# A change to a kernel

A Trainium2 kernel in raw Bass. Each change is traced through the code before it is run; then its result is given, and at the end why.

## The inputs

From the reference program:

~~~python
kernel_name = 'mk_adaln_attn_ffn_d1_seqx_r4_ed4c62'
~~~

The reference program's inputs, by name, type and shape:

~~~text
x: float32 [128, 64, 1024]
itok_B_0_15: int32 [128]
L0_cond_weights: float32 [16, 64, 64]
L0_attn_Wqkv: float32 [1024, 768]
L0_attn_bqkv: float32 [768]
L0_attn_Wo: float32 [256, 1024]
L0_attn_bo: float32 [1024]
L0_cond2_weight: float32 [16, 1024, 1024]
L0_ffn_W: float32 [1024, 1024]
L0_ffn_b: float32 [1024]
L0_ffn_A: float32 [64, 1024]
L0_ffn_B: float32 [1024, 64]
L0_ffn_gate_w: float32 [4, 1024]
L0_ffn_gate_b: float32 [4]
~~~

## The kernel

This version passes the check below. Parts that the changes do not touch are left out, as marked.

~~~python
from contextlib import ExitStack
import concourse.bass as bass
from concourse import mybir
F32, F16, I32 = mybir.dt.float32, mybir.dt.float16, mybir.dt.int32
ALU = mybir.AluOpType
ACT = mybir.ActivationFunctionType
AX = mybir.AxisListType
P = 128
S = 64
T = 1024
K = T // P
DH = 256
NC = 16
R = 64
RANKS = (8, 16, 32, 64)
G4 = len(RANKS)
RG = R + G4
BT = K * S
PT2 = 2 * BT
GR = 2 * PT2
RING = 4
PART = 2
STAGE = 2
UNIT = PART * T
TS = 4
PIECES = ((0, T), (T, T + T // 2), (T + T // 2, 2 * T))
NPC = len(PIECES)
SX = 16.0
SZ = 4.0
SC = 16.0
SW = 256.0
SP = 256.0
SU = 32.0
SO = SZ * SU
SQ = SZ * SC
EXP_SCALE = 1.0 / (SQ * SQ * DH ** 0.5)
MASKED = -1.0e30
B_QK, B_V, B_O, B_F, NBIAS = 0, 4, 6, 14, 22
def wait(eng, sem, i, a, b):
    if isinstance(i, int):
        if a * i + b > 0:
            eng.wait_ge(sem, a * i + b)
    else:
        assert a + b > 0, "the first looped step would wait for nothing: peel it"
        eng.wait_ge(sem, a * i + b)
def build(nc, NB, x_in, ids_in, wc_in, wqkv_in, wo_in, w2_in, w_in, ag_in, bl_in, bias_in, gb_in, out, x1, ws):
    NP = NB // 2
    GA = NP // 2
    IA = GA // 2
    NSL, GB, IB = NP, GA, IA
    assert GA % RING == 0 and NB <= P
    HALF, NLOAD = NB // 2, NC + 1
    UNITS_A, UNITS = NC * TS, NC * TS + K // PART
    assert UNITS_A == NP
    FA = 8 * GA
    ctx = ExitStack()
    with ctx:
        def sb(name, shape, dt):
            return ctx.enter_context(nc.sbuf_tensor(name, shape, dt))
        def sem(name):
            return ctx.enter_context(nc.semaphore(name))
# ... lines 62 to 70 left out
        NQ = 3 * DH
# ... lines 72 to 75 left out
        wo_h = wa[:, o0:o0 + 2 * T].rearrange("p (k n) -> p k n", k=2)
        wo_l = wa[:, o0 + 2 * T:o0 + 4 * T].rearrange("p (k n) -> p k n", k=2)
        ag = sb("ag", [P, K, 2 * RG], F16)
        bl_h = sb("bl_h", [P, T], F16)
        bl_l = sb("bl_l", [P, T], F16)
        xs = sb("xs", [P, 2, K, 2 * P], F16)
        zh_flat = sb("zh", [P, 2 * NQ], F16)
        zl_flat = sb("zl", [P, 2 * NQ], F16)
        zh = zh_flat[:, :].rearrange("p (r n) -> p r n", r=2)
        zl = zl_flat[:, :].rearrange("p (r n) -> p r n", r=2)
        qkh = sb("qkh", [P, 4, P], F16)
        qkl = sb("qkl", [P, 4, P], F16)
        wcf = sb("wcf", [P, 4, 2 * P], F32)
        wch = sb("wch", [P, 2, 2 * P], F16)
        wcl = sb("wcl", [P, 2, 2 * P], F16)
        sm = sb("sm", [P, P], F32)
# ... lines 92 to 94 left out
        pth = sb("pth", [P, P], F16)
        ptl = sb("ptl", [P, P], F16)
        uh = sb("uh", [P, P], F16)
        ul = sb("ul", [P, P], F16)
        oh = sb("oh", [P, 2, 2, 2 * P], F16)
        ol = sb("ol", [P, 2, 2, 2 * P], F16)
        tt = zh_flat[:, 0:8 * P].bitcast(F32).rearrange("p (r m n) -> p r m n", r=2, m=2)
        yf = zl_flat[:, 0:8 * P].bitcast(F32).rearrange("p (r m n) -> p r m n", r=2, m=2)
        y_flat = sb("y", [P, 8 * K * P], F16)
        yhl = y_flat[:, :].rearrange("p (r k n) -> p r k n", r=2, k=K)
        yh, yl = yhl[:, :, :, 0:2 * P], yhl[:, :, :, 2 * P:4 * P]
        gt = sb("gt", [P, RG], F32)
        gs = sb("gs", [P, 2, RG], F32)
        gb = sb("gb", [P, 2, G4], F32)
# ... lines 109 to 122 left out
        bias = sb("bias", [P, NBIAS], F32)
        biasq = sb("biasq", [P, 6], F32)
# ... lines 125 to 129 left out
        def carve(rows_, n):
            taken[0] += n
            assert taken[0] <= 2 * K * P
            return scratch[0:rows_, taken[0] - n:taken[0]]
# ... lines 134 to 153 left out
        E_, CNT, ONE, UPTO, USED = (per_c[:, n:n + 1] for n in range(5))
        START = [per_c[:, 5 + n:6 + n] for n in range(2)]
        VALID = [per_c[:, 7 + n:8 + n] for n in range(2)]
        KEY = [per_c[:, 9 + n:10 + n] for n in range(2)]
        AT = [per_c[:, 11 + n:12 + n] for n in range(2)]
        late = sb("late", [1, 2], F32)
        order = sb("order", [1, NB + NSL + 3 * NLOAD + 2], I32)
        SRC, NEED, COND, STREAM, AFTER = 0, NB, NB + NSL, NB + NSL + NLOAD, NB + NSL + 2 * NLOAD
        BEGIN = AFTER + NLOAD
        S_OWN, S_SLOT, S_COUNT, S_UPTO, S_KEYS, S_ROWKEYS, S_SEGMENTS = 3, 10, 11, 12, 23, 24, 40
        bank = [ctx.enter_context(nc.psum_tensor(f"bank{n}", [P, 512], F32)) for n in range(8)]
        zps = [[bank[0], bank[1]], [bank[2], bank[3]]]
        qkps, chps, wops = bank[4], bank[5], [bank[6], bank[7]]
        c2ps, fps, gps, trps = bank[0:4], [bank[4], bank[5]], bank[6], bank[7]
        mtps = trps[:, 0:P].bitcast(F16)
        s_ids, s_bias, s_gb = sem("ids_loaded"), sem("biases_loaded"), sem("gate_bias_loaded")
        s_x_first = sem("x_of_pair_0_loaded")
        s_unit = [sem(f"weight_unit_{n}_loaded") for n in ("even", "odd")]
        s_wuh, s_wul = sem("unit_piece_hi"), sem("unit_piece_lo")
        s_us = [sem(f"weight_unit_{n}_stored") for n in ("even", "odd")]
        s_pt = [sem(f"condition_part{t}_loaded") for t in range(TS)]
        s_wh, s_wl = sem("weight_hi_made"), sem("weight_lo_made")
        s_cst, s_pm0, s_zero = sem("constants_made"), sem("pool_memsets"), sem("zeros_made")
        s_bq = sem("scaled_biases")
        s_sort, s_sp = sem("sort_step"), sem("sort_products")
        s_order = sem("order_ready")
        s_x, s_slots = [sem("x_even_loaded"), sem("x_odd_loaded")], sem("first_slots_loaded")
        s_st = [sem("x1_even_stored"), sem("x1_odd_stored")]
        s_last = sem("x1_last_stored")
        s_out = [sem("out_even_stored"), sem("out_odd_stored")]
        s_wc = [sem(f"mix{n}_loaded") for n in range(4)]
        s_xh, s_xl = sem("x_hi"), sem("x_lo")
        s_z, s_zh, s_zl = sem("z_done"), sem("z_hi"), sem("z_lo")
        s_wch, s_wcl = sem("mix_hi"), sem("mix_lo")
        s_qk, s_qkh, s_qkl = sem("qk_done"), sem("qk_hi"), sem("qk_lo")
# ... lines 189 to 194 left out
        s_f, s_ft, s_res = sem("out_chunk_done"), sem("residual_biased"), sem("out_chunk_residual")
# ... lines 196 to 210 left out
                               wo_h[:, k, c], wo_l[:, k, c]))
        chunks.append((ag_in.rearrange("p (k n) -> p k n", k=K), late_f[:, 0:K * RG].rearrange("p (k n) -> p k n", k=K),
                       ag[:, :, 0:RG], ag[:, :, RG:2 * RG]))
        chunks.append((bl_in, late_f[:, T:2 * T], bl_h[:, :], bl_l[:, :]))
        NCH = len(chunks)
        s_chunk = [sem(f"chunk{n}_loaded") for n in range(NCH)]
        def unit_halves(q, final):
            if final is not None:
                return [wf[:, h * K * T + final * UNIT:h * K * T + (final + 1) * UNIT] for h in range(2)]
            return [split_w[:, q % 2, h, :] for h in range(2)]
        def group_cols(g, lo=0, n=GR):
            return xr[:, bass.ds((g % RING) * GR + lo, n)]
        def batch_view(i, q, b):
            v = group_cols(2 * i + q // 2, (q % 2) * PT2 + b * BT, BT)
            return v.rearrange("p (k s) -> p k s", k=K)
        def split_view(q, b, half):
            return xs[:, q % 2, :, half * P + b * S:half * P + (b + 1) * S]
        def chunk_view(g, m):
            return group_cols(g).rearrange("p (b k s) -> p b k s", b=4, k=K)[:, :, m, :]
        def group_before(i, u):
            if u == 1:
                return i, 0
            return None if isinstance(i, int) and i == 0 else (i - 1, 1)
        def out_share(q, n, last):
            if last and q >= 2:
                return [] if q == 2 else [2 * n, 2 * n + 1]
            return [4 * (q % 2) + n]
        def x_ready(eng, i, q, phase_b):
            u = (q // 2) % 2
            n = q // 4
            if phase_b and isinstance(i, int) and i == 0 and q < 2:
                eng.wait_ge(s_slots, 64)
            elif phase_b:
                wait(eng, s_x[u], i, 64, 16 * IA + 64 * (n + u))
            elif isinstance(i, int) and i == 0 and q == 0:
                eng.wait_ge(s_x_first, 16)
            else:
                wait(eng, s_x[u], i, 16, 16 * (n + 1))
        block = ctx.enter_context(nc.Block())
        @block.sync
        def _(sp):
            def load_x(i, u):
                sp.dma_start(group_cols(2 * i + u), x_in[bass.ds(2 * i + u, 1), :, :].rearrange("a p n -> (a p) n")
                             ).then_inc(s_x[u], 16)
            def load_mix(i, q):
                n = q % 4
                wait(sp, s_wcl, i, 4, q - 3)
                sp.sem_inc(s_turn_sp, 1)
                for b in range(2):
                    e = sp.value_load(idr_i[0:1, bass.ds(8 * i + 2 * q + b, 1)], min_val=0, max_val=NC - 1)
                    dst = wcf[b * S:(b + 1) * S, n, :].rearrange("p (t d) -> p t d", t=2)[:, :, b * S:(b + 1) * S]
                    src = wc_in[bass.ds(e, 1), :, :, :].rearrange("a c t d -> (a c) t d")
                    sp.dma_start(dst, src).then_inc(s_wc[n], 16)
            def load_chunk(n):
                src, dst, _, _ = chunks[n]
                sp.dma_start(dst, src).then_inc(s_chunk[n], 16)
            def store_x1(i, u):
                wait(sp, s_res, i, 16, 8 * (u + 1))
                sp.sem_inc(s_turn_sp, 1)
                sp.dma_start(x1[bass.ds(4 * (2 * i + u), 4), :, :].rearrange("b p n -> p b n"),
                             group_cols(2 * i + u).rearrange("p (b n) -> p b n", b=4)).then_inc(s_st[u], 16)
            def load_unit(i, q):
                if isinstance(i, int) and 4 * i + q >= UNITS_A:
                    n = 4 * i + q - UNITS_A
                    src = w_in[:, n * UNIT:(n + 1) * UNIT]
                else:
                    src = w2_in[bass.ds(i, 1), :, q * UNIT:(q + 1) * UNIT].rearrange("a p n -> (a p) n")
                sp.dma_start(stage[:, q % 2, :], src).then_inc(s_unit[q % 2], 16)
            def store_unit(i, q):
                dst = ws[bass.ds(i, 1), :, q, :, :].rearrange("a p h n -> (a p) h n")
                sp.dma_start(dst, split_w[:, q % 2, :, :]).then_inc(s_us[q % 2], 16)
            def unit_turn(i, q, load=True):
                wait(sp, s_wul, i, 4 * NPC, NPC * (q - 1))
                sp.sem_inc(s_turn_sp, 1)
                if q < 2:
                    store_unit(i - 1, q + 2)
                else:
                    store_unit(i, q - 2)
                if load:
                    load_unit(i, q)
            def batches(i, u):
                return [sp.value_load(order[0:1, bass.ds(SRC + 4 * (2 * i + u) + b, 1)], min_val=0, max_val=NB - 1)
                        for b in range(4)]
            sp.dma_start(idr_i[:, :], ids_in.to_broadcast([P, NB])).then_inc(s_ids, 16)
            sp.dma_start(idc_i[0:NB, :], ids_in.rearrange("a b -> b a")).then_inc(s_ids, 16)
            sp.dma_start(group_cols(0, 0, PT2), x_in[0, :, 0:PT2]).then_inc(s_x_first, 16)
            for n in range(2):
                load_chunk(n)
            sp.dma_start(bias[:, :], bias_in).then_inc(s_bias, 16)
            for n in range(2, 5):
                load_chunk(n)
            sp.dma_start(group_cols(0, PT2, PT2), x_in[0, :, PT2:GR]).then_inc(s_x[0], 16)
            sp.wait_ge(s_ids, 32)
            sp.wait_ge(s_zero, 1)
            load_chunk(5)
            load_mix(0, 0)
            for n in range(6, K):
                load_chunk(n)
            load_mix(0, 1)
            for n in range(2):
                sp.sem_inc(s_us[n], 16)
            load_unit(0, 0)
            load_x(0, 1)
            load_unit(0, 1)
            for n in range(K, NCH):
# ... lines 316 to 318 left out
            def body(i, first=False, last=False):
                for u in range(2):
                    if not last:
                        wait(sp, s_st[u], i, 16, 0)
                        sp.sem_inc(s_turn_sp, 1)
                        wait(sp, s_x[u], i, 16, 16)
                        sp.sem_inc(s_turn_sp, 1)
                        load_x(i + 1, u)
# ... lines 327 to 353 left out
            def load_slots(i, u, rs):
                for b, r in enumerate(rs):
                    sp.dma_start(group_cols(2 * i + u, b * BT, BT),
                                 x1[bass.ds(r, 1), :, :].rearrange("a p n -> (a p) n")).then_inc(s_x[u], 16)
            def store_out(i, u):
                rs = batches(i, u)
                wait(sp, s_res, i, 16, FA + 8 * (u + 1))
                sp.sem_inc(s_turn_sp, 1)
                for b, r in enumerate(rs):
                    sp.dma_start(out[bass.ds(r, 1), :, :].rearrange("a p n -> (a p) n"),
                                 group_cols(2 * i + u, b * BT, BT)).then_inc(s_out[u], 16)
# ... lines 365 to 371 left out
            def body_b(i, first=False, last=False):
                for u in range(2):
                    if not last:
                        rs = batches(i + 1, u)
                        wait(sp, s_out[u], i, 64, 0)
                        sp.sem_inc(s_turn_sp, 1)
                        wait(sp, s_x[u], i, 64, 16 * IA + 64 * u)
                        sp.sem_inc(s_turn_sp, 1)
                        load_slots(i + 1, u, rs)
                    if u == 1:
                        store_out(i, 0)
                    elif not first:
                        store_out(i - 1, 1)
            body_b(0, first=True)
            with sp.Fori(1, IB - 1) as i:
                body_b(i)
            body_b(IB - 1, last=True)
            store_out(IB - 1, 1)
            for u in range(2):
                sp.wait_ge(s_out[u], 64 * IB)
        @block.gpsimd
        def _(pool):
            pool.memset(ident[:, :], 0.0).then_inc(s_pm0, 1)
            pool.memset(ones[:, :], 1.0).then_inc(s_pm0, 1)
            pool.memset(ONE, 1.0).then_inc(s_pm0, 1)
            pool.iota(cols[:, 0:1], pattern=[[0, 1]], base=0, channel_multiplier=1,
                      allow_small_or_imprecise_dtypes=True).then_inc(s_cst, 1)
            pool.iota(iota_e[:, :], pattern=[[1, NC]], base=0, channel_multiplier=0,
                      allow_small_or_imprecise_dtypes=True).then_inc(s_cst, 1)
            pool.iota(iota_s[:, :], pattern=[[1, NB]], base=0, channel_multiplier=0,
                      allow_small_or_imprecise_dtypes=True).then_inc(s_cst, 1)
            pool.iota(E_, pattern=[[0, 1]], base=0, channel_multiplier=1,
                      allow_small_or_imprecise_dtypes=True).then_inc(s_cst, 1)
            pool.wait_ge(s_pm0, 3)
            pool.affine_select(out=lower[:, :], in_=ones[:, 0:NB], compare_op=ALU.is_gt, fill=0.0, base=0,
# ... lines 407 to 419 left out
            def link(ins):
                done[0] += 1
                ins.then_inc(s_sort, 1)
                pool.wait_ge(s_sort, done[0])
# ... lines 424 to 472 left out
            PACE = 8
# ... lines 474 to 513 left out
        def _(act):
            Copy, Iden = ACT.Copy, ACT.Identity
            def x_hi(i, q, phase_b=False):
                x_ready(act, i, q, phase_b)
                for b in range(2):
                    last = nc.scalar.activation(split_view(q, b, 0), batch_view(i, q, b), Copy, scale=SX)
                last.then_inc(s_xh, 1)
            def mix_hi(i, q):
                wait(act, s_wc[q % 4], i, 32, 32 * (q // 4 + 1))
                wait(act, s_u, i, 4, q - 1)
                nc.scalar.activation(wch[:, q % 2, :], wcf[:, q % 4, :], Copy, scale=SC).then_inc(s_wch, 1)
            def chunk_hi(n):
                _, src, hi, _ = chunks[n]
                act.wait_ge(s_chunk[n], 16)
                nc.scalar.activation(hi, src, Copy, scale=SW).then_inc(s_wh, 1)
            x_hi(0, 0)
            for n in range(K):
                chunk_hi(n)
                if n == 5:
                    mix_hi(0, 0)
                if n == 6:
                    x_hi(0, 1)
            def unit_hi(i, q, pieces, final=None):
                for c in pieces:
                    if c == 0:
                        wait(act, s_unit[q % 2], i, 32, 16 * (q // 2) + 16)
                        if final is None:
                            wait(act, s_us[q % 2], i, 32, 16 * (q // 2))
                    lo, hi = PIECES[c]
                    nc.scalar.activation(unit_halves(q, final)[0][:, lo:hi], stage[:, q % 2, lo:hi], Copy,
                                         scale=SW).then_inc(s_wuh, 1)
            def out_chunks(i, u, ms, phase_b=False):
                n0 = FA if phase_b else 0
                b0 = B_F if phase_b else B_O
                for m in ms:
                    x_ready(act, i, 2 * u + 1, phase_b)
                    split = (NP if phase_b else 0) + 2 * u + 2
                    wait(act, s_xl, i, 4, split)
                    ring = chunk_view(2 * i + u, m)
                    nc.scalar.activation(ring, ring, Iden, bias=bias[:, b0 + m:b0 + m + 1]).then_inc(s_ft, 1)
            def z_hi(i, q):
                wait(act, s_z, i, 4, q + 1)
                for h in range(2):
                    e = nc.scalar.activation(zh[:, q % 2, h * 384:(h + 1) * 384], zps[q % 2][h][:, 0:384], Copy,
                                             scale=SZ / (SX * SW))
                e.then_inc(s_zh, 1)
            def a_step(i, q, last=False):
                u, j = q // 2, q % 2
                before = group_before(i, u)
                def oo(n):
                    if before:
                        out_chunks(*before, out_share(q, n, last))
                    elif n % 2 == 1:
                        chunk_hi(K + 2 * q + n // 2)
                end = last and q == 3
                if end:
                    oo(0)
                else:
                    unit_hi(i, q, (0, 1))
                wait(act, s_qk, i, 4, q + 1)
                for c in range(4):
                    e = nc.scalar.activation(qkh[:, c, :], qkps[:, c * P:(c + 1) * P], Iden, bias=biasq[:, c:c + 1])
                e.then_inc(s_qkh, 1)
                if not end:
                    mix_hi(i, q + 1)
                unit_hi(i, q, (0,) if end else (2,))
                oo(1 if end else 0)
                wait(act, s_sm, i, 4, q + 1)
                nc.scalar.activation(ex[:, :], sm[:, :], ACT.Exp, bias=soft[:, 0:1], scale=-1.0,
                                     accum_out=soft[:, 1:2]).then_inc(s_e, 1)
                if not (last and q >= 2):
                    x_hi(i, q + 2)
                oo(2 if end else 1)
                wait(act, s_t, i, 4, q + 1)
                nc.scalar.copy(pth[:, :], chps[:, 0:P]).then_inc(s_pth, 1)
                if end:
                    unit_hi(i, q, (1,))
                oo(3 if end else 2)
                wait(act, s_u, i, 4, q + 1)
                nc.scalar.activation(uh[:, :], chps[:, 0:P], Copy, scale=SU / (SC * SP)).then_inc(s_uh, 1)
                if end:
                    unit_hi(i, q, (2,))
                else:
                    z_hi(i, q + 1)
                    oo(3)
                wait(act, s_o, i, 4, q + 1)
                for c in range(2):
                    e = nc.scalar.activation(oh[:, u, c, j * P:(j + 1) * P], chps[:, c * P:(c + 1) * P], Iden,
                                             bias=biasq[:, 4 + c:5 + c])
                e.then_inc(s_oh, 1)
            def a_body(i, last=False):
                for q in range(4):
                    a_step(i, q, last)
# ... lines 607 to 617 left out
            def y_set(i, q, t):
                wait(act, s_c2, i, 16, 4 * q + t + 1 + TS)
                wait(act, s_yf, i, 16, 4 * q + t - 1)
                src = c2ps[t][:, :].rearrange("p (m h n) -> p m h n", m=2, h=2)
                nc.scalar.activation(tt[:, t % 2, :, :], src[:, :, 1, :], Copy, scale=1.0 / SW).then_inc(s_tt, 1)
                wait(act, s_yf, i, 16, 4 * q + t + 1)
                nc.scalar.copy(yh[:, q // 2, 2 * t:2 * t + 2, (q % 2) * P:(q % 2 + 1) * P], yf[:, t % 2, :, :]
                               ).then_inc(s_yh, 1)
            def gate_copy(i, q):
                wait(act, s_g, i, 4, q + 1)
                wait(act, s_gs, i, 4, q)
                nc.scalar.copy(gt[:, :], gps[:, RG:2 * RG]).then_inc(s_gt, 1)
            def gate_exp(i, u):
                wait(act, s_dd, i, 2, u + 1)
                nc.scalar.activation(ee[:, :, :], dd[:, :, :], ACT.Exp).then_inc(s_ee, 1)
            def middle_copy(i, u):
                wait(act, s_mt, i, 2, u + 1)
                nc.scalar.copy(mT[:, :], mtps).then_inc(s_mT, 1)
# ... lines 636 to 664 left out
            def b_body(i, first=False, last=False):
                for q in range(4):
                    b_step(i, q, first, last)
# ... lines 668 to 677 left out
        def _(dve):
# ... lines 679 to 684 left out
            def link(ins):
                done[0] += 1
                ins.then_inc(s_sort, 1)
                dve.wait_ge(s_sort, done[0])
            def dve_copy(n, dst, src):
                dve.wait_ge(s_sp, n)
                return v.tensor_copy(dst, src)
# ... lines 692 to 707 left out
            def unit_lo(i, q, pieces, final=None):
                for c in pieces:
                    wait(dve, s_wuh, i, 4 * NPC, NPC * q + c + 1)
                    lo, hi = PIECES[c]
                    high, low = unit_halves(q, final)
                    v.scalar_tensor_tensor(out=low[:, lo:hi], in0=stage[:, q % 2, lo:hi], scalar=SW,
                                           in1=high[:, lo:hi], op0=ALU.mult, op1=ALU.subtract).then_inc(s_wul, 1)
            def x_lo(i, q, b, phase_b=False):
                x_ready(dve, i, q, phase_b)
                wait(dve, s_xh, i, 4, (NP if phase_b else 0) + q + 1)
                e = v.scalar_tensor_tensor(out=split_view(q, b, 1), in0=batch_view(i, q, b), scalar=SX,
                                           in1=split_view(q, b, 0), op0=ALU.mult, op1=ALU.subtract)
                if b == 1:
                    e.then_inc(s_xl, 1)
            def mix_lo(i, q):
                wait(dve, s_wch, i, 4, q + 1)
                v.scalar_tensor_tensor(out=wcl[:, q % 2, :], in0=wcf[:, q % 4, :], scalar=SC, in1=wch[:, q % 2, :],
                                       op0=ALU.mult, op1=ALU.subtract).then_inc(s_wcl, 1)
            def chunk_lo(n):
                _, src, hi, lo = chunks[n]
                dve.wait_ge(s_wh, n + 1)
                v.scalar_tensor_tensor(out=lo, in0=src, scalar=SW, in1=hi, op0=ALU.mult,
                                       op1=ALU.subtract).then_inc(s_wl, 1)
            link(dve_copy(1, CNT, trps[0:NC, 0:1]))
            for b in range(2):
                x_lo(0, 0, b)
            for n in range(K):
                chunk_lo(n)
                if n == 0:
                    link(dve_copy(2, UPTO, trps[0:NC, 0:1]))
                if n == 5:
                    mix_lo(0, 0)
                if n == 6:
                    for b in range(2):
                        x_lo(0, 1, b)
            def residual(i, u, ms, phase_b=False):
                n0 = FA if phase_b else 0
                for m in ms:
                    wait(dve, s_ft, i, 16, n0 + 8 * u + m + 1)
                    wait(dve, s_f, i, 16, n0 + 8 * u + m + 1)
                    ring = chunk_view(2 * i + u, m)
                    if phase_b:
                        cross = fps[m % 2][:, 2 * P:4 * P].rearrange("p (b s) -> p b s", b=4)
                        v.scalar_tensor_tensor(out=ring, in0=cross, scalar=1.0 / (SX * SW), in1=ring,
                                               op0=ALU.mult, op1=ALU.add).then_inc(s_fs, 1)
                        wait(dve, s_fs, i, 16, 8 * u + m + 1)
                    src, scale = (fps, 1.0 / (SX * SW)) if phase_b else (wops, 1.0 / (SO * SW))
                    v.scalar_tensor_tensor(out=ring, in0=src[m % 2][:, 0:2 * P].rearrange("p (b s) -> p b s", b=4),
                                           scalar=scale, in1=ring, op0=ALU.mult, op1=ALU.add).then_inc(s_res, 1)
            def z_lo(i, q):
                wait(dve, s_zh, i, 4, q + 1)
                for h in range(2):
                    c = slice(h * 384, (h + 1) * 384)
                    e = v.scalar_tensor_tensor(out=zl[:, q % 2, c], in0=zps[q % 2][h][:, 0:384],
                                               scalar=SZ / (SX * SW), in1=zh[:, q % 2, c], op0=ALU.mult,
                                               op1=ALU.subtract)
                e.then_inc(s_zl, 1)
            def a_step(i, q, last=False):
                u, j = q // 2, q % 2
                before = group_before(i, u)
                def oo(n):
                    if before:
                        residual(*before, out_share(q, n, last))
                    elif n % 2 == 1:
                        chunk_lo(K + 2 * q + n // 2)
                end = last and q == 3
                if end:
                    oo(0)
                else:
                    unit_lo(i, q, (0, 1))
                wait(dve, s_qkh, i, 4, q + 1)
                for c in range(4):
                    e = v.scalar_tensor_tensor(out=qkl[:, c, :], in0=qkps[:, c * P:(c + 1) * P],
                                               scalar=biasq[:, c:c + 1], in1=qkh[:, c, :], op0=ALU.add,
                                               op1=ALU.subtract)
                e.then_inc(s_qkl, 1)
                if end:
                    unit_lo(i, q, (0,))
                else:
                    mix_lo(i, q + 1)
                oo(1 if end else 0)
                wait(dve, s_s, i, 4, q + 1)
                dve.sem_inc(s_turn_dve, 1)
                v.tensor_tensor_reduce(out=sm[:, :], in0=chps[:, 0:P], in1=mask[:, :], scale=-EXP_SCALE,
                                       scalar=3.0e38, op0=ALU.add, op1=ALU.min,
                                       accum_out=soft[:, 0:1]).then_inc(s_sm, 1)
                wait(dve, s_e, i, 4, q + 1)
                v.reciprocal(soft[:, 2:3], soft[:, 1:2]).then_inc(s_r, 1)
                wait(dve, s_r, i, 4, q + 1)
                v.tensor_scalar(pn[:, :], ex[:, :], soft[:, 2:3], SP, ALU.mult, ALU.mult).then_inc(s_p, 1)
                if not end:
                    unit_lo(i, q, (2,))
                if not (last and q >= 2):
                    x_lo(i, q + 2, 0)
                oo(2 if end else 1)
                wait(dve, s_pth, i, 4, q + 1)
                v.tensor_tensor(ptl[:, :], chps[:, 0:P], pth[:, :], ALU.subtract).then_inc(s_ptl, 1)
                if not (last and q >= 2):
                    x_lo(i, q + 2, 1)
                if end:
                    unit_lo(i, q, (1,))
                oo(3 if end else 2)
                wait(dve, s_uh, i, 4, q + 1)
                v.scalar_tensor_tensor(out=ul[:, :], in0=chps[:, 0:P], scalar=SU / (SC * SP), in1=uh[:, :],
                                       op0=ALU.mult, op1=ALU.subtract).then_inc(s_ul, 1)
                if end:
                    unit_lo(i, q, (2,))
                else:
                    z_lo(i, q + 1)
                    oo(3)
                wait(dve, s_oh, i, 4, q + 1)
                for c in range(2):
                    e = v.scalar_tensor_tensor(out=ol[:, u, c, j * P:(j + 1) * P], in0=chps[:, c * P:(c + 1) * P],
                                               scalar=biasq[:, 4 + c:5 + c], in1=oh[:, u, c, j * P:(j + 1) * P],
                                               op0=ALU.add, op1=ALU.subtract)
                e.then_inc(s_ol, 1)
            def a_body(i, last=False):
                for q in range(4):
                    a_step(i, q, last)
# ... lines 827 to 837 left out
            def y_set(i, q, t):
                wait(dve, s_yl, i, 16, 4 * q + t - 1)
                wait(dve, s_tt, i, 16, 4 * q + t + 1)
                src = c2ps[t][:, :].rearrange("p (m h n) -> p m h n", m=2, h=2)
                v.scalar_tensor_tensor(out=yf[:, t % 2, :, :], in0=src[:, :, 0, :], scalar=1.0 / SW, in1=tt[:, t % 2, :, :],
                                       op0=ALU.mult, op1=ALU.add).then_inc(s_yf, 1)
                wait(dve, s_yh, i, 16, 4 * q + t + 1)
                c = slice((q % 2) * P, (q % 2 + 1) * P)
                v.tensor_tensor(yl[:, q // 2, 2 * t:2 * t + 2, c], yf[:, t % 2, :, :], yh[:, q // 2, 2 * t:2 * t + 2, c],
                                ALU.subtract).then_inc(s_yl, 1)
            def gate_sum(i, q):
                wait(dve, s_gt, i, 4, q + 1)
                v.tensor_tensor(gs[:, q % 2, :], gps[:, 0:RG], gt[:, :], ALU.add).then_inc(s_gs, 1)
            STEPS = 12
            def gating(i, u, part):
                n = [0 if part == 1 else 5]
                def link(ins):
                    n[0] += 1
                    ins.then_inc(s_chain, 1)
                    wait(dve, s_chain, i, 2 * STEPS, u * STEPS + n[0])
# ... lines 858 to 920 left out
            def b_body(i, first=False, last=False):
                for q in range(4):
                    b_step(i, q, first, last)
# ... lines 924 to 934 left out
        def _(pe):
            mm = nc.tensor.matmul
            def three(dst, pairs):
                n = len(pairs)
                for k, (ah, al, bh, bl) in enumerate(pairs):
                    mm(dst, ah, bh, start=(k == 0), stop=False)
                    mm(dst, ah, bl, start=False, stop=False)
                    e = mm(dst, al, bh, start=False, stop=(k == n - 1))
                return e
            def sort_counts():
                pe.wait_ge(s_cst, 9)
                pe.wait_ge(s_sort, S_OWN)
                mm(trps[0:NC, 0:1], own[0:NB, :], ones[0:NB, 0:1], start=True, stop=True).then_inc(s_sp, 1)
            def sort_upto():
                pe.wait_ge(s_sort, S_COUNT)
                mm(trps[0:NC, 0:1], tri[:, NC:2 * NC], CNT, start=True, stop=True).then_inc(s_sp, 1)
            def sort_keys():
                pe.wait_ge(s_sort, S_KEYS)
                mm(trps[0:NC, 0:2 * NC], ones[0:NC, 0:NC], diag[:, :], start=True, stop=True).then_inc(s_sp, 1)
            def sort_rows():
                pe.wait_ge(s_sort, S_SEGMENTS)
                mm(trps[0:1, 0:NB], cols[0:NB, 0:1], hot[0:NB, :], start=True, stop=True)
                for r, by in enumerate(((E_, E_), (None, ONE), START, (ONE, ONE))):
                    dst = trps[0:1, NB + r * NLOAD:NB + (r + 1) * NLOAD]
                    for u in range(2):
                        if by[u] is not None:
                            mm(dst, by[u], load_hot[u], start=(u == 0 or by[0] is None), stop=(u == 1))
                dst = trps[0:1, NB + 4 * NLOAD:NB + 4 * NLOAD + NSL]
                for u in range(2):
                    last = mm(dst, ONE, begun[u], start=(u == 0), stop=(u == 1))
                last.then_inc(s_sp, 1)
            def z_part(i, q, ks, start_up=False):
                if ks[0] == 0:
                    wait(pe, s_xl, i, 4, q + 1)
                    wait(pe, s_zl, i, 4, q - 1)
                for k in ks:
                    if start_up:
                        pe.wait_ge(s_wl, k + 1)
                    a, b = xs[:, q % 2, k, 0:P], xs[:, q % 2, k, P:2 * P]
                    for lhs, rhs in ((a, wq_h), (a, wq_l), (b, wq_h)):
                        for h in range(2):
                            e = mm(zps[q % 2][h][:, 0:384], lhs, rhs[:, k, h * 384:(h + 1) * 384],
                                   start=(k == 0 and lhs is a and rhs is wq_h),
                                   stop=(k == K - 1 and lhs is b))
                if ks[-1] == K - 1:
                    e.then_inc(s_z, 1)
            def out_products(i, u, ms):
                wait(pe, s_ol, i, 4, 2 * u + 2)
                for m in ms:
                    wait(pe, s_res, i, 16, 8 * u + m - 1)
                    c = slice(m * P, (m + 1) * P)
                    three(wops[m % 2][:, 0:2 * P],
                          [(wo_h[:, d, c], wo_l[:, d, c], oh[:, u, d, :], ol[:, u, d, :]) for d in range(2)]
                          ).then_inc(s_f, 1)
            def a_step(i, q, last=False):
                u, j = q // 2, q % 2
                more = not (last and q == 3)
                zz = (lambda *ks: z_part(i, q + 1, ks)) if more else (lambda *ks: None)
                r = q % 2
                before = group_before(i, u)
                def oo(n):
                    if before:
                        out_products(*before, out_share(q, n, last))
                zz(0, 1)
                if not more:
                    oo(0)
                wait(pe, s_zl, i, 4, q + 1)
                wait(pe, s_wcl, i, 4, q + 1)
                for c in range(4):
                    d = slice(c * P, (c + 1) * P)
                    e = three(qkps[:, d], [(zh[:, r, d], zl[:, r, d], wch[:, r, 0:P], wcl[:, r, 0:P])])
                e.then_inc(s_qk, 1)
                if not more:
                    pe.wait_ge(s_z, NP)
                    pe.sem_inc(s_c2, TS - 1)
                zz(2, 3)
                oo(0 if more else 1)
                wait(pe, s_qkl, i, 4, q + 1)
                wait(pe, s_ol, i, 4, q)
                three(chps[:, 0:P], [(qkh[:, c, :], qkl[:, c, :], qkh[:, 2 + c, :], qkl[:, 2 + c, :])
                                     for c in range(2)]).then_inc(s_s, 1)
                zz(4, 5)
                oo(1 if more else 2)
                wait(pe, s_p, i, 4, q + 1)
                nc.tensor.transpose(chps[:, 0:P], pn[:, :], ident[:, :]).then_inc(s_t, 1)
                zz(6)
                oo(2 if more else 3)
                wait(pe, s_ptl, i, 4, q + 1)
                three(chps[:, 0:P], [(wch[:, r, P:2 * P], wcl[:, r, P:2 * P], pth[:, :], ptl[:, :])]).then_inc(s_u, 1)
                zz(7)
                if more:
                    oo(3)
                wait(pe, s_ul, i, 4, q + 1)
                for c in range(2):
                    d = slice(2 * DH + c * P, 2 * DH + (c + 1) * P)
                    e = three(chps[:, c * P:(c + 1) * P], [(zh[:, r, d], zl[:, r, d], uh[:, :], ul[:, :])])
                e.then_inc(s_o, 1)
            def a_body(i, last=False):
                for q in range(4):
                    a_step(i, q, last)
            sort_counts()
            sort_upto()
            z_part(0, 0, range(K), start_up=True)
            sort_keys()
            a_step(0, 0)
            sort_rows()
            a_step(0, 1)
            pe.wait_ge(s_wl, K + 4)
            pe.wait_ge(s_sort, S_SEGMENTS + 1)
            a_step(0, 2)
            a_step(0, 3)
            with pe.Fori(1, IA - 1) as i:
                a_body(i)
            a_body(IA - 1, last=True)
            out_products(IA - 1, 1, range(K))
# ... lines 1050 to 1066 left out
            def gate(i, q):
                u, c = q // 2, slice((q % 2) * P, (q % 2 + 1) * P)
                wait(pe, s_yl, i, 16, 4 * q + 4)
                wait(pe, s_gs, i, 4, q)
                if isinstance(i, int) and i == 0 and q == 0:
                    pe.wait_ge(s_wl, NCH)
                for k in range(K):
                    mm(gps[:, 0:2 * RG], yh[:, u, k, c], ag[:, k, :], start=(k == 0), stop=False)
                for k in range(K):
                    e = mm(gps[:, 0:RG], yl[:, u, k, c], ag[:, k, 0:RG], start=False, stop=(k == K - 1))
                e.then_inc(s_g, 1)
            def transposes(i, u):
                wait(pe, s_m, i, 4, 2 * u + 2)
                for h in range(2):
                    e = nc.tensor.transpose(mtps[:, h * P:(h + 1) * P], mhl[:, h, :], ident16[:, :])
                e.then_inc(s_mt, 1)
            def ffn_main(i, u, m):
                if isinstance(i, int) and i == 0 and u == 0 and m == 0:
                    pe.wait_ge(s_wul, NPC * UNITS)
                wait(pe, s_res, i, 16, FA + 8 * u + m - 1)
                c = slice(m * P, (m + 1) * P)
                for k in range(K):
                    mm(fps[m % 2][:, :], wf_h[:, k, c], yhl[:, u, k, :], start=(k == 0), stop=False)
                for k in range(K):
                    mm(fps[m % 2][:, 0:2 * P], wf_l[:, k, c], yh[:, u, k, :], start=False, stop=False)
            def ffn_lora(i, u, m):
                wait(pe, s_mT, i, 2, u + 1)
                c = slice(m * P, (m + 1) * P)
                dst = fps[m % 2][:, 0:2 * P]
                mm(dst, bl_h[:, c], mT[:, :], start=False, stop=False)
                mm(dst, bl_l[:, c], mT[:, :], start=False, stop=True).then_inc(s_f, 1)
            def ffn(i, u, ms):
                for m in ms:
                    ffn_main(i, u, m)
                    ffn_lora(i, u, m)
# ... lines 1102 to 1118 left out
            def b_body(i, first=False):
                for q in range(4):
                    b_step(i, q, first)
# ... lines 1122 to 1133 left out
def kernel(x, itok_B_0_15, L0_cond_weights, L0_attn_Wqkv, L0_attn_bqkv, L0_attn_Wo, L0_attn_bo, L0_cond2_weight,
# ... lines 1135 to 1140 left out
    NB = x.shape[0]
    def chunked(w):
        return np.ascontiguousarray(w.reshape(-1, P, w.shape[1]).transpose(1, 0, 2).reshape(P, -1))
    wc = a["L0_cond_weights"]
    bias = np.concatenate([a[n].reshape(-1, P).T for n in ("L0_attn_bqkv", "L0_attn_bo", "L0_ffn_b")], axis=1)
# ... lines 1146 to 1161 left out
    args = {n: nc.dram_tensor(n, v.shape, mybir.dt.from_np(v.dtype), kind="ExternalInput").ap()
            for n, v in arrays.items()}
    out = nc.dram_tensor("out", [NB, P, BT], F32, kind="ExternalOutput").ap()
    x1 = nc.dram_tensor("x1", [NB, P, BT], F32, kind="Internal").ap()
    ws = nc.dram_tensor("ws", [NC, P, TS, 2, K * T // TS], mybir.dt.float16, kind="Internal").ap()
# ... lines 1167 to 1171 left out
~~~

## The check

Each version is built for the chip and then run in the instruction-level simulator with its race detector on. The run must end, and the outputs must be finite and agree with the reference within bounds. A version can fail by a data race, a semaphore race, a deadlock, NaN or inf, wrong values, a read of memory that it has not written, or a refusal by the build. The simulator fills memory that was never written with NaN and refuses most reads of bytes that still belong to an earlier tile.

## Change 1, to the kernel above

~~~diff
--- before.py
+++ after.py
@@ -25,6 +25,7 @@
 TS = 4
 PIECES = ((0, T), (T, T + T // 2), (T + T // 2, 2 * T))
 NPC = len(PIECES)
+TAIL = ((0, 4), (4, 6), (6, 8))
 SX = 16.0
 SZ = 4.0
 SC = 16.0
@@ -79,10 +80,10 @@
         bl_h = sb("bl_h", [P, T], F16)
         bl_l = sb("bl_l", [P, T], F16)
         xs = sb("xs", [P, 2, K, 2 * P], F16)
-        zh_flat = sb("zh", [P, 2 * NQ], F16)
-        zl_flat = sb("zl", [P, 2 * NQ], F16)
-        zh = zh_flat[:, :].rearrange("p (r n) -> p r n", r=2)
-        zl = zl_flat[:, :].rearrange("p (r n) -> p r n", r=2)
+        zs_flat = sb("zs", [P, 2 * 2 * 2 * DH], F16)
+        zs = zs_flat[:, :].rearrange("p (r b n) -> p r b n", r=2, b=2)
+        zvh = sb("zvh", [P, 2, DH], F16)
+        zvl = sb("zvl", [P, 2, DH], F16)
         qkh = sb("qkh", [P, 4, P], F16)
         qkl = sb("qkl", [P, 4, P], F16)
         wcf = sb("wcf", [P, 4, 2 * P], F32)
@@ -98,8 +99,8 @@
         ul = sb("ul", [P, P], F16)
         oh = sb("oh", [P, 2, 2, 2 * P], F16)
         ol = sb("ol", [P, 2, 2, 2 * P], F16)
-        tt = zh_flat[:, 0:8 * P].bitcast(F32).rearrange("p (r m n) -> p r m n", r=2, m=2)
-        yf = zl_flat[:, 0:8 * P].bitcast(F32).rearrange("p (r m n) -> p r m n", r=2, m=2)
+        tt = zs_flat[:, 0:8 * P].bitcast(F32).rearrange("p (r m n) -> p r m n", r=2, m=2)
+        yf = zs_flat[:, 8 * P:16 * P].bitcast(F32).rearrange("p (r m n) -> p r m n", r=2, m=2)
         y_flat = sb("y", [P, 8 * K * P], F16)
         yhl = y_flat[:, :].rearrange("p (r k n) -> p r k n", r=2, k=K)
         yh, yl = yhl[:, :, :, 0:2 * P], yhl[:, :, :, 2 * P:4 * P]
@@ -163,7 +164,8 @@
         S_OWN, S_SLOT, S_COUNT, S_UPTO, S_KEYS, S_ROWKEYS, S_SEGMENTS = 3, 10, 11, 12, 23, 24, 40
         bank = [ctx.enter_context(nc.psum_tensor(f"bank{n}", [P, 512], F32)) for n in range(8)]
         zps = [[bank[0], bank[1]], [bank[2], bank[3]]]
-        qkps, chps, wops = bank[4], bank[5], [bank[6], bank[7]]
+        ZCOLS = ((0, 2 * DH), (2 * DH, 3 * DH))
+        qps, kps, chps, wops = bank[4], [bank[0], bank[2]], bank[5], [bank[6], bank[7]]
         c2ps, fps, gps, trps = bank[0:4], [bank[4], bank[5]], bank[6], bank[7]
         mtps = trps[:, 0:P].bitcast(F16)
         s_ids, s_bias, s_gb = sem("ids_loaded"), sem("biases_loaded"), sem("gate_bias_loaded")
@@ -214,6 +216,8 @@
         chunks.append((bl_in, late_f[:, T:2 * T], bl_h[:, :], bl_l[:, :]))
         NCH = len(chunks)
         s_chunk = [sem(f"chunk{n}_loaded") for n in range(NCH)]
+        def qk_block(r, c):
+            return qps[:, c * P:(c + 1) * P] if c < 2 else kps[r][:, (c - 2) * P:(c - 1) * P]
         def unit_halves(q, final):
             if final is not None:
                 return [wf[:, h * K * T + final * UNIT:h * K * T + (final + 1) * UNIT] for h in range(2)]
@@ -261,6 +265,9 @@
                     dst = wcf[b * S:(b + 1) * S, n, :].rearrange("p (t d) -> p t d", t=2)[:, :, b * S:(b + 1) * S]
                     src = wc_in[bass.ds(e, 1), :, :, :].rearrange("a c t d -> (a c) t d")
                     sp.dma_start(dst, src).then_inc(s_wc[n], 16)
+                    again = wcf[(1 - b) * S:(2 - b) * S, n, b * S:(b + 1) * S]
+                    sp.dma_start(again, wc_in[bass.ds(e, 1), :, 0, :].rearrange("a c d -> (a c) d")
+                                 ).then_inc(s_wc[n], 16)
             def load_chunk(n):
                 src, dst, _, _ = chunks[n]
                 sp.dma_start(dst, src).then_inc(s_chunk[n], 16)
@@ -299,13 +306,13 @@
             sp.dma_start(bias[:, :], bias_in).then_inc(s_bias, 16)
             for n in range(2, 5):
                 load_chunk(n)
-            sp.dma_start(group_cols(0, PT2, PT2), x_in[0, :, PT2:GR]).then_inc(s_x[0], 16)
             sp.wait_ge(s_ids, 32)
             sp.wait_ge(s_zero, 1)
             load_chunk(5)
             load_mix(0, 0)
             for n in range(6, K):
                 load_chunk(n)
+            sp.dma_start(group_cols(0, PT2, PT2), x_in[0, :, PT2:GR]).then_inc(s_x[0], 16)
             load_mix(0, 1)
             for n in range(2):
                 sp.sem_inc(s_us[n], 16)
@@ -386,9 +393,14 @@
             with sp.Fori(1, IB - 1) as i:
                 body_b(i)
             body_b(IB - 1, last=True)
-            store_out(IB - 1, 1)
-            for u in range(2):
-                sp.wait_ge(s_out[u], 64 * IB)
+            rs = batches(IB - 1, 1)
+            for lo, hi in TAIL:
+                sp.wait_ge(s_res, FA + 16 * IB - K + hi)
+                for b, r in enumerate(rs):
+                    sp.dma_start(out[bass.ds(r, 1), :, lo * S:hi * S].rearrange("a p n -> (a p) n"),
+                                 group_cols(GB - 1, b * BT + lo * S, (hi - lo) * S)).then_inc(s_out[1], 16)
+            sp.wait_ge(s_out[0], 64 * IB)
+            sp.wait_ge(s_out[1], 64 * (IB - 1 + len(TAIL)))
         @block.gpsimd
         def _(pool):
             pool.memset(ident[:, :], 0.0).then_inc(s_pm0, 1)
@@ -519,7 +531,7 @@
                     last = nc.scalar.activation(split_view(q, b, 0), batch_view(i, q, b), Copy, scale=SX)
                 last.then_inc(s_xh, 1)
             def mix_hi(i, q):
-                wait(act, s_wc[q % 4], i, 32, 32 * (q // 4 + 1))
+                wait(act, s_wc[q % 4], i, 64, 64 * (q // 4 + 1))
                 wait(act, s_u, i, 4, q - 1)
                 nc.scalar.activation(wch[:, q % 2, :], wcf[:, q % 4, :], Copy, scale=SC).then_inc(s_wch, 1)
             def chunk_hi(n):
@@ -529,10 +541,8 @@
             x_hi(0, 0)
             for n in range(K):
                 chunk_hi(n)
-                if n == 5:
-                    mix_hi(0, 0)
-                if n == 6:
-                    x_hi(0, 1)
+            mix_hi(0, 0)
+            x_hi(0, 1)
             def unit_hi(i, q, pieces, final=None):
                 for c in pieces:
                     if c == 0:
@@ -553,10 +563,12 @@
                     nc.scalar.activation(ring, ring, Iden, bias=bias[:, b0 + m:b0 + m + 1]).then_inc(s_ft, 1)
             def z_hi(i, q):
                 wait(act, s_z, i, 4, q + 1)
-                for h in range(2):
-                    e = nc.scalar.activation(zh[:, q % 2, h * 384:(h + 1) * 384], zps[q % 2][h][:, 0:384], Copy,
-                                             scale=SZ / (SX * SW))
-                e.then_inc(s_zh, 1)
+                for b in range(2):
+                    at = slice(b * S, (b + 1) * S)
+                    nc.scalar.activation(zs[at, q % 2, b, :], zps[q % 2][0][at, :], Copy,
+                                         scale=SZ / (SX * SW)).then_inc(s_zh, 1)
+                nc.scalar.activation(zvh[:, q % 2, :], zps[q % 2][1][:, 0:DH], Copy,
+                                     scale=SZ / (SX * SW)).then_inc(s_zh, 1)
             def a_step(i, q, last=False):
                 u, j = q // 2, q % 2
                 before = group_before(i, u)
@@ -572,8 +584,9 @@
                     unit_hi(i, q, (0, 1))
                 wait(act, s_qk, i, 4, q + 1)
                 for c in range(4):
-                    e = nc.scalar.activation(qkh[:, c, :], qkps[:, c * P:(c + 1) * P], Iden, bias=biasq[:, c:c + 1])
-                e.then_inc(s_qkh, 1)
+                    e = nc.scalar.activation(qkh[:, c, :], qk_block(q % 2, c), Iden, bias=biasq[:, c:c + 1])
+                    if c % 2 == 1:
+                        e.then_inc(s_qkh, 1)
                 if not end:
                     mix_hi(i, q + 1)
                 unit_hi(i, q, (0,) if end else (2,))
@@ -735,11 +748,9 @@
                 chunk_lo(n)
                 if n == 0:
                     link(dve_copy(2, UPTO, trps[0:NC, 0:1]))
-                if n == 5:
-                    mix_lo(0, 0)
-                if n == 6:
-                    for b in range(2):
-                        x_lo(0, 1, b)
+            mix_lo(0, 0)
+            for b in range(2):
+                x_lo(0, 1, b)
             def residual(i, u, ms, phase_b=False):
                 n0 = FA if phase_b else 0
                 for m in ms:
@@ -755,13 +766,16 @@
                     v.scalar_tensor_tensor(out=ring, in0=src[m % 2][:, 0:2 * P].rearrange("p (b s) -> p b s", b=4),
                                            scalar=scale, in1=ring, op0=ALU.mult, op1=ALU.add).then_inc(s_res, 1)
             def z_lo(i, q):
-                wait(dve, s_zh, i, 4, q + 1)
-                for h in range(2):
-                    c = slice(h * 384, (h + 1) * 384)
-                    e = v.scalar_tensor_tensor(out=zl[:, q % 2, c], in0=zps[q % 2][h][:, 0:384],
-                                               scalar=SZ / (SX * SW), in1=zh[:, q % 2, c], op0=ALU.mult,
-                                               op1=ALU.subtract)
-                e.then_inc(s_zl, 1)
+                for b in range(2):
+                    wait(dve, s_zh, i, 12, 3 * q + b + 1)
+                    at, other = slice(b * S, (b + 1) * S), slice((1 - b) * S, (2 - b) * S)
+                    v.scalar_tensor_tensor(out=zs[other, q % 2, b, :], in0=zps[q % 2][0][at, :],
+                                           scalar=SZ / (SX * SW), in1=zs[at, q % 2, b, :], op0=ALU.mult,
+                                           op1=ALU.subtract).then_inc(s_zl, 1)
+                wait(dve, s_zh, i, 12, 3 * q + 3)
+                v.scalar_tensor_tensor(out=zvl[:, q % 2, :], in0=zps[q % 2][1][:, 0:DH],
+                                       scalar=SZ / (SX * SW), in1=zvh[:, q % 2, :], op0=ALU.mult,
+                                       op1=ALU.subtract).then_inc(s_zl, 1)
             def a_step(i, q, last=False):
                 u, j = q // 2, q % 2
                 before = group_before(i, u)
@@ -775,9 +789,9 @@
                     oo(0)
                 else:
                     unit_lo(i, q, (0, 1))
-                wait(dve, s_qkh, i, 4, q + 1)
                 for c in range(4):
-                    e = v.scalar_tensor_tensor(out=qkl[:, c, :], in0=qkps[:, c * P:(c + 1) * P],
+                    wait(dve, s_qkh, i, 8, 2 * q + c // 2 + 1)
+                    e = v.scalar_tensor_tensor(out=qkl[:, c, :], in0=qk_block(q % 2, c),
                                                scalar=biasq[:, c:c + 1], in1=qkh[:, c, :], op0=ALU.add,
                                                op1=ALU.subtract)
                 e.then_inc(s_qkl, 1)
@@ -966,20 +980,23 @@
             def z_part(i, q, ks, start_up=False):
                 if ks[0] == 0:
                     wait(pe, s_xl, i, 4, q + 1)
-                    wait(pe, s_zl, i, 4, q - 1)
+                    wait(pe, s_zl, i, 12, 3 * (q - 1))
                 for k in ks:
                     if start_up:
                         pe.wait_ge(s_wl, k + 1)
                     a, b = xs[:, q % 2, k, 0:P], xs[:, q % 2, k, P:2 * P]
                     for lhs, rhs in ((a, wq_h), (a, wq_l), (b, wq_h)):
-                        for h in range(2):
-                            e = mm(zps[q % 2][h][:, 0:384], lhs, rhs[:, k, h * 384:(h + 1) * 384],
+                        for h, (lo, hi) in enumerate(ZCOLS):
+                            e = mm(zps[q % 2][h][:, 0:hi - lo], lhs, rhs[:, k, lo:hi],
                                    start=(k == 0 and lhs is a and rhs is wq_h),
                                    stop=(k == K - 1 and lhs is b))
                 if ks[-1] == K - 1:
                     e.then_inc(s_z, 1)
             def out_products(i, u, ms):
                 wait(pe, s_ol, i, 4, 2 * u + 2)
+                if isinstance(i, int) and i == 0 and u == 0 and 0 in ms:
+                    pe.wait_ge(s_wl, K + 4)
+                    pe.wait_ge(s_sort, S_SEGMENTS + 1)
                 for m in ms:
                     wait(pe, s_res, i, 16, 8 * u + m - 1)
                     c = slice(m * P, (m + 1) * P)
@@ -998,11 +1015,14 @@
                 zz(0, 1)
                 if not more:
                     oo(0)
-                wait(pe, s_zl, i, 4, q + 1)
                 wait(pe, s_wcl, i, 4, q + 1)
-                for c in range(4):
-                    d = slice(c * P, (c + 1) * P)
-                    e = three(qkps[:, d], [(zh[:, r, d], zl[:, r, d], wch[:, r, 0:P], wcl[:, r, 0:P])])
+                wait(pe, s_zl, i, 12, 3 * q + 2)
+                for b in range(2):
+                    at = slice(b * S, (b + 1) * S)
+                    for c in range(4):
+                        dst, z_c = qk_block(r, c)[:, at], zs[:, r, b, c * P:(c + 1) * P]
+                        mm(dst, z_c, wch[:, r, at], start=True, stop=False)
+                        e = mm(dst, z_c, wcl[:, r, at], start=False, stop=True)
                 e.then_inc(s_qk, 1)
                 if not more:
                     pe.wait_ge(s_z, NP)
@@ -1025,9 +1045,10 @@
                 if more:
                     oo(3)
                 wait(pe, s_ul, i, 4, q + 1)
+                wait(pe, s_zl, i, 12, 3 * q + 3)
                 for c in range(2):
-                    d = slice(2 * DH + c * P, 2 * DH + (c + 1) * P)
-                    e = three(chps[:, c * P:(c + 1) * P], [(zh[:, r, d], zl[:, r, d], uh[:, :], ul[:, :])])
+                    d = slice(c * P, (c + 1) * P)
+                    e = three(chps[:, d], [(zvh[:, r, d], zvl[:, r, d], uh[:, :], ul[:, :])])
                 e.then_inc(s_o, 1)
             def a_body(i, last=False):
                 for q in range(4):
@@ -1039,8 +1060,6 @@
             a_step(0, 0)
             sort_rows()
             a_step(0, 1)
-            pe.wait_ge(s_wl, K + 4)
-            pe.wait_ge(s_sort, S_SEGMENTS + 1)
             a_step(0, 2)
             a_step(0, 3)
             with pe.Fori(1, IA - 1) as i:
~~~

### Trace

1. The diff, in order.
- `TAIL` is a new constant of three chunk ranges.
- `zh_flat`/`zl_flat` give way to `zs` [P, 2·2·2·DH], `zvh` and `zvl`; `tt` and `yf` now alias `zs_flat`.
- `qkps` gives way to `qps` = bank 4 and `kps` = banks 0 and 2. `ZCOLS` splits z 512/256. `qk_block` is new.
- `load_mix` issues two more DMAs, so `s_wc` moves by 64 per load.
- The second half of x is loaded later on SP.
- The last `store_out` becomes three pieces, with new `s_out[1]` totals.
- `mix_hi`/`x_hi` and `mix_lo`/`x_lo` at start-up move after the chunk loop.
- `z_hi`/`z_lo` become three instructions each, so `s_zh`/`s_zl` count 3 per step; `s_qkh` counts 2 per step.
- PE: `z_part`, the qk products and the o products change waits and operands. The `s_wl`/`s_sort` waits move into `out_products`.

2. Space and names. Before: 2 × 1536 × 2 = 6144 bytes per partition. After: 2048 × 2 + 2 × 512 × 2 = 6144. `zs` has r stride 1024 = 8P elements, so `tt` covers r=0 and `yf` covers r=1, ending at 16P = 2048, exactly in bounds.

3. Does the packed product compute the same thing? For b=0, `zs[0:64, r, 0]` holds z_hi of batch 0, and `zs[64:128, r, 0]` gets z_lo through `zs[other, q % 2, b, :]`. The weight columns `at` = 0:64 need the same mix block in both row halves. `dst` fills rows 0:64, t=0, columns 0:64; `again` fills rows 64:128, columns 0:64. For b=1, `dst` fills rows 64:128, columns 64:128, and `again` rows 0:64, columns 64:128. The four t=0 blocks are disjoint, and contraction over 128 partitions yields (zh+zl)ᵀ·w. `wch` and then `wcl` are accumulated, so the sum is the former three terms plus a tiny fourth. The t=1 half keeps its block diagonal and its zeros, which the u product needs.

4. Semaphore `s_wc`. Four DMAs of 16 give 64. `mix_hi(i, 0)` waits 64i+64. `mix_hi(i, 4)` uses n=0 and waits 64i+128, the first use of that slot within i+1's numbering. The next load into a slot still waits `s_wcl` at 4i+q-3, that is, until `mix_lo` of four steps earlier has read it. Only full totals are waited for, which is what the Trainium skill's DMA page demands of a counting semaphore.

5. `z_hi`/`z_lo` counts. For step q the increments are 3q+1, 3q+2, 3q+3. `z_lo` for b waits 12i+3q+b+1, matching the b-th activation; the V part waits 3q+3. While DVE reads bank 0 partitions 0–63, ACT may read bank 0 partitions 64–127. Is that a collision? The Trainium skill's PSUM page measures different quadrants of one bank as clean, and 0–63 and 64–127 share none. ACT's V read is in bank 1 while DVE is on bank 0 b=1, and DVE follows it into bank 1 only after 3q+3.

6. Legality of the crossed write. DVE takes in0 from PSUM and in1 from SBUF, both starting at `at`, and writes 64 partitions starting at 0 or 64. There is one PSUM tensor and one SBUF tensor, so the two-SBUF-input hang clause does not arise. The output is 2-byte but in SBUF.

7. k blocks written over z. For q=0, r=0, c=2,3 go to columns 0:256 of bank 0, the bank where z for q and k sits. PE first waits `s_zl` at 12i+3q+2. The second `z_lo` increment follows both DVE reads of bank 0, and each of those waited for ACT's read. V is in bank 1, untouched. `z_part` of q+1 runs in banks 2 and 3, so no open accumulation group shares bank 0. Each `start=True` is followed at once by its closing matmul, so clearing the bank's bits harms no open group.

8. Can `z_part(q+2)` overwrite k of step q before it is read? Its own wait, `3 * (q - 1)` with its q equal to q+2, covers only `z_lo(q)`, which precedes the qk read, so that wait is insufficient alone. PE program order has `wait(pe, s_qkl, i, 4, q + 1)` in `a_step(q)` before the scores, ahead of `a_step(q+1)` where `z_part(q+2)` starts. `s_qkl` rises after DVE's c=3, itself after both `s_qkh` increments. First trip: z(2) follows `s_qkl` ≥ 1. Last step: bank 2 is free by `s_qkl` ≥ 64 before any later PE use. Bank 4 for step q+1 rests on the same line.

9. `s_qkh`: ACT increments after c=1 (bank 4) and c=3 (kps). DVE waits 8i+2q+1 for c=0,1 and 8i+2q+2 for c=2,3, so DVE is in bank 4 while ACT is in bank 0 or 2. No conflict.

10. Reuse of zs, zvh, zvl. `z_hi(q)` waits `s_z` for q, raised by `zz(7)` in PE's `a_step(q-1)`. qk and o of q-2 belong to `a_step(q-2)`, earlier on PE, where matmuls complete in program order. The V product waits 3q+3, after `zvl`, and `zvh` precedes it. Phase B's `tt` waits on `s_c2` values that include real products after the last qk, so aliasing r=0 is ordered; `yf` follows `tt`. Parts of cond_set are left out.

11. z shape: `ZCOLS` gives 512 fp32 columns, exactly one 2 KiB bank, and 256 in the other. The `start`/`stop` conditions still mark one first and one last per bank.

12. Moved PE waits. The removed pair, `s_wl` ≥ K+4 and `s_sort` ≥ 41, stood before `a_step(0, 2)`. The first `out_products` is there: `group_before(0, 1)` = (0, 0) and `out_share(2, 0)` = [0], so `0 in ms` holds. `out_products` first uses bank 7 for m=1, later. The qk and z products between use neither wo nor bank 7. Chunks K..K+3 are made in steps 0 and 1 (`K + 2 * q + n // 2`), before step 2 on ACT and DVE, so the wait can be met. Delaying it blocks nothing earlier.

13. Start-up order. ACT: eight chunks, `mix_hi(0,0)`, `x_hi(0,1)`; DVE mirrors it. `z_part(0,0)` needs only `s_xl` ≥ 1 and `s_wl`. SP issues x's second half after chunk 7 and before `load_mix(0, 1)`, whose `s_wcl` threshold is negative and skipped. No cycle appears.

14. Tail. `FA + 16 * IB - K + hi` with K=8 gives total−4, −2, 0: exactly the last group's chunks below 4, 6, 8. `GB - 1` equals 2(IB−1)+1. Columns `b * BT + lo * S` match the (b k s) view and the `lo * S:hi * S` slice of `out`. `s_out[1]` receives 64 × (IB−1) earlier plus 3 × 64, total 64 × (IB+2), the waited value. Later chunks touch disjoint columns.

15. Weighing. No fault emerges. The riskiest new access is k written into the z bank; `s_zl` at 3q+2 closes its start and PE's `s_qkl` wait its reuse. The residual risk is in left-out phase boundary lines. The forecast is a pass.

Verdict before the run: it passes the check (chance of passing: 84 in 100).

### Result

The version passed the check.

## Why change 1 passed

A near version failed with a data race:

~~~text
PsumBankConflict: PSUM bank conflict (core 0): DVE READ(bank4) and the earlier Activation READ(bank4) both use PSUM bank 4, partitions 0-31, and nothing orders them: the earlier instruction is Activation instruction #24 and engine DVE is only synchronized with Activation instructions through #21.
Prior Instruction I-3590 : ACT Activation out=[dt.float16@qkh_set+384:[[512, 128], [1, 128]]] in=[dt.float32@bank4_set+384:[[512, 128], [1, 128]], dt.float32@biasq_set+3:[[6, 128], [1, 1]], 1, 0] func=ActivationFunctionType.Identity  update:S[qk_hi]++1
[cut]
~~~

From that version to this one:

~~~diff
--- before.py
+++ after.py
@@ -166,5 +166,5 @@
         zps = [[bank[0], bank[1]], [bank[2], bank[3]]]
         ZCOLS = ((0, 2 * DH), (2 * DH, 3 * DH))
-        qkps, chps, wops = bank[4], bank[5], [bank[6], bank[7]]
+        qps, kps, chps, wops = bank[4], [bank[0], bank[2]], bank[5], [bank[6], bank[7]]
         c2ps, fps, gps, trps = bank[0:4], [bank[4], bank[5]], bank[6], bank[7]
         mtps = trps[:, 0:P].bitcast(F16)
@@ -217,4 +217,6 @@
         NCH = len(chunks)
         s_chunk = [sem(f"chunk{n}_loaded") for n in range(NCH)]
+        def qk_block(r, c):
+            return qps[:, c * P:(c + 1) * P] if c < 2 else kps[r][:, (c - 2) * P:(c - 1) * P]
         def unit_halves(q, final):
             if final is not None:
@@ -583,6 +585,7 @@
                 wait(act, s_qk, i, 4, q + 1)
                 for c in range(4):
-                    nc.scalar.activation(qkh[:, c, :], qkps[:, c * P:(c + 1) * P], Iden, bias=biasq[:, c:c + 1]
-                                         ).then_inc(s_qkh, 1)
+                    e = nc.scalar.activation(qkh[:, c, :], qk_block(q % 2, c), Iden, bias=biasq[:, c:c + 1])
+                    if c % 2 == 1:
+                        e.then_inc(s_qkh, 1)
                 if not end:
                     mix_hi(i, q + 1)
@@ -788,6 +791,6 @@
                     unit_lo(i, q, (0, 1))
                 for c in range(4):
-                    wait(dve, s_qkh, i, 16, 4 * q + c + 1)
-                    e = v.scalar_tensor_tensor(out=qkl[:, c, :], in0=qkps[:, c * P:(c + 1) * P],
+                    wait(dve, s_qkh, i, 8, 2 * q + c // 2 + 1)
+                    e = v.scalar_tensor_tensor(out=qkl[:, c, :], in0=qk_block(q % 2, c),
                                                scalar=biasq[:, c:c + 1], in1=qkh[:, c, :], op0=ALU.add,
                                                op1=ALU.subtract)
@@ -1014,9 +1017,9 @@
                     oo(0)
                 wait(pe, s_wcl, i, 4, q + 1)
+                wait(pe, s_zl, i, 12, 3 * q + 2)
                 for b in range(2):
-                    wait(pe, s_zl, i, 12, 3 * q + b + 1)
                     at = slice(b * S, (b + 1) * S)
                     for c in range(4):
-                        dst, z_c = qkps[:, c * P + b * S:c * P + (b + 1) * S], zs[:, r, b, c * P:(c + 1) * P]
+                        dst, z_c = qk_block(r, c)[:, at], zs[:, r, b, c * P:(c + 1) * P]
                         mm(dst, z_c, wch[:, r, at], start=True, stop=False)
                         e = mm(dst, z_c, wcl[:, r, at], start=False, stop=True)
~~~

The easiest place to break was the early start of the low halves. DVE now reads a qk block before ACT has finished all four, so the two engines can be in one PSUM bank at once. Three changes together keep them apart: ACT raises `s_qkh` only after c=1 and c=3 (`if c % 2 == 1:`), `qk_block` puts c=0,1 in bank 4 and c=2,3 in `kps[r]` (bank 0 or 2), and DVE waits `wait(dve, s_qkh, i, 8, 2 * q + c // 2 + 1)`. DVE enters bank 4 only after ACT's c=1, and the k bank only after ACT's c=3.

The near version kept all four blocks in `qkps` = bank 4 and released DVE after every block, with `4 * q + c + 1`. Its message names ACT's read at `bank4_set+384`, the c=3 block, as instruction #24, with DVE synchronized only through #21. By that count of three more, #21 is likely c=0, so DVE's read is likely its c=0 read. The rule, from the message and the Trainium skill's PSUM page, is that two engines' reads of one bank and quadrant collide even at disjoint columns.

Moving k over z's bank is made safe by `wait(pe, s_zl, i, 12, 3 * q + 2)`, which follows both engines' bank 0 or 2 reads; PE's `s_qkl` wait guards the bank's next z.

On a chip. No chip run of this version is shown, and a pass in the simulator leaves that open.

The trace in hindsight. The forecast was right. Step 9 decided it: increments after c=1 and c=3 match the bank split, which is just what the near version lacked; steps 7 and 8 close the reuse of the z bank. The recounts hold: 6144 bytes on both sides, 64 per `s_wc` load, 3 per step on `s_zh` and `s_zl`, `s_out[1]` total 64 × (IB+2). Step 10's claim that `s_c2` orders `tt` and `yf` after the last qk rested partly on the left-out cond_set, as it said; the result settles that, and the phase-boundary doubt of step 15, for the simulator only.

To carry over. When a change lets a second engine start on part of a PSUM result while the first still reads the rest, check that each semaphore increment falls where the first engine leaves a bank (in the shared quadrants), because disjoint columns of one bank do not separate them.
